# A change to a kernel

A Trainium2 kernel in raw Bass. Each change is traced through the code before it is run; then its result is given, and at the end why.

## The inputs

From the reference program:

~~~python
kernel_name = 'mk_metaformer_d1_conv_nchw512_r2_c18b30'
~~~

The reference program's inputs, by name, type and shape:

~~~text
x: float32 [8, 256, 32, 32]
L0_conv_qkv_w: float32 [768, 256, 1, 1]
L0_conv_agg_dw_w: float32 [768, 1, 5, 5]
L0_conv_agg_pw_w: float32 [768, 8, 1, 1]
L0_conv_proj_w: float32 [256, 512, 1, 1]
L0_conv_bn_gamma: float32 [256]
L0_conv_bn_beta: float32 [256]
L0_conv_bn_mean: float32 [256]
L0_conv_bn_var: float32 [256]
L0_ffn_router_w: float32 [11, 256]
L0_ffn_W1: float32 [6, 256, 341]
L0_ffn_b1: float32 [6, 341]
L0_ffn_W2: float32 [6, 341, 256]
L0_ffn_b2: float32 [6, 256]
~~~

## The kernel

This version passes the check below. Parts that the changes do not touch are left out, as marked.

~~~python
import numpy as np
from contextlib import ExitStack
import concourse.bass as bass
from concourse import mybir
F32 = mybir.dt.float32
F16 = mybir.dt.float16
U32 = mybir.dt.uint32
ALU = mybir.AluOpType
ACT = mybir.ActivationFunctionType
AX_X = mybir.AxisListType.X
P = 128
B, C, HH, WW = 8, 256, 32, 32
T = HH * WW
CT = C // P
QKV = 3 * C
QT = QKV // P
DIM = 8
TAPS = 5
E, F = 6, 341
FT = (E * F + P - 1) // P
NP_ = 11
CH = 512
NCH = T // CH
TT = T // P
HG = P // DIM
RD = P + HG
WB = 2
GB = 4
LAG = 3
STEP = CH // 2
X_SCALE, W_SCALE, G_SCALE = 256.0, 64.0, 16.0
LN_C_EPS, LN_T_EPS, ATT_EPS, BN_EPS = 1e-6, 1e-5, 1e-15, 1e-5
CENTER = (TAPS // 2) * TAPS + TAPS // 2
LAST_TAP = CENTER + 1
BASE_TAPS = [CENTER + TAPS, CENTER - TAPS, CENTER - 1, CENTER + 2 * TAPS, CENTER - 2 * TAPS, CENTER - 2]
PAIRS = (1, 2, 0)
def base_taps(s, m):
    return (0 if m in (2, 3) else len(BASE_TAPS)) if s == 0 else 3
def tap_order(s, pair):
    skip = BASE_TAPS[:base_taps(s, 2 * pair)] + [CENTER, LAST_TAP]
    return [CENTER] + [t for t in range(TAPS * TAPS) if t not in skip] + [LAST_TAP, None]
def tap_ops(s):
    return [(pair, tap, m) for pair in PAIRS for tap in tap_order(s, pair) for m in (2 * pair, 2 * pair + 1)]
def schedule():
    o = []
    given = set()
    waiting = []
    stream = [(s, f) for s in range(B) for f in range(NCH * FT)]
    todo = list(stream)
    unsplit = []
    def give(*items, n=1):
        for it in items:
            o.append(it)
            given.add(it)
            if it[0] in BANKED and n > 1:
                base(n)
    def base(n):
        o.extend(waiting[:n])
        del waiting[:n]
    def rest():
        base(len(waiting))
    def add_base(s, a):
        waiting.extend(("base", s, m, i) for m in (a, a + 1) for i in range(base_taps(s, m)))
    def second(k):
        s, n = stream[k]
        give(("second", s, n))
        if n % FT == FT - 1:
            give(("final", s, n // FT))
    def fill(k):
        for _ in range(k):
            if todo and ("low", todo[0][0], 1, CT - 1) in given and (("exp", todo[0][0]) in given or todo[0][1] < 2):
                i = len(stream) - len(todo)
                give(("ffn",) + todo.pop(0))
                while unsplit and ("exp", unsplit[0][0]) in given:
                    give(("gsplit",) + unsplit.pop(0))
                unsplit.append(stream[i])
                if i >= LAG:
                    second(i - LAG)
            base(1)
    def left(s):
        return sum(it[0] == s for it in todo)
    def qkv(s, m):
        return [("qkv", s, m, ch) for ch in range(NCH)]
    def agg(s, m):
        return [("agg", s, m, ch) for ch in range(NCH)]
    def norm_in(s):
        return [[("squares", s, 0, 0)], [("squares", s, 0, 1), ("sums", s, 0)],
                [], [("stats", s, 0), ("rnorm", s, 0)], [],
                [("rbc", s, 0, 0), ("rbc", s, 0, 1)], [("apply", s, 0, 0)], [("apply", s, 0, 1)]]
    def norm_out(s):
        return [[("high", s, 0, 0)], [("low", s, 0, 0), ("high", s, 0, 1)], [("low", s, 0, 1)]]
    give(("squares", 0, 0, 0), ("squares", 0, 0, 1), ("sums", 0, 0), ("weights", 0), ("stats", 0, 0), ("rnorm", 0, 0), ("rbc", 0, 0, 0), ("rbc", 0, 0, 1), ("apply", 0, 0, 0),
         ("apply", 0, 0, 1), ("weights", 1), ("high", 0, 0, 0), ("low", 0, 0, 0), ("high", 0, 0, 1), ("low", 0, 0, 1))
    give(*[it for m in range(2, QT) for it in qkv(0, m)])
    add_base(0, 2)
    add_base(0, 4)
    for j in range(B + 1):
        d, c, a, f = j < B, j >= 1, j + 1 < B, j + 2 < B
        new, nxt = j - 1, j + 1
        n = 3 if j == 0 else 1
        if c:
            give(*agg(new, 0), *agg(new, 1))
            fill(1)
            for t in range(TT):
                give(("att", new, 1, t))
                if t == 3:
                    fill(1)
                    give(("scale", new, 1, 0))
            give(("scale", new, 1, 1))
        if j == 0:
            for group in norm_in(1)[:2]:
                give(*group)
        if d:
            give(*qkv(j, 0), *qkv(j, 1), n=n)
            add_base(j, 0)
            if j == 0:
                for group in norm_in(1)[2:]:
                    give(*group, n=n)
        out = norm_out(nxt) if a else [[], [], []]
        toks = [("tok", j, t) for t in range(TT)] if d else []
        if c:
            fill(2)
            give(*[("back", new, 1, ch, g) for ch in range(NCH) for g in range(2)])
            fill(1)
            give(("proj", new, 0, 0), *out[0], *toks[:2])
            give(("proj", new, 0, 1), *toks[2:4])
            give(("proj", new, 1, 0), *out[1], *toks[4:6])
            give(("proj", new, 1, 1), *toks[6:])
        else:
            give(*out[0], *out[1])
        if c:
            give(*out[2])
            fill(1 if d else 2)
            give(("squares", new, 1, 0), ("squares", new, 1, 1), ("sums", new, 1))
        else:
            give(*out[2], *toks, n=n)
        if d:
            give(("relu_q", j, 0))
            give(("kv", j, 0, 0), ("kv", j, 0, 1), n=n)
            give(("mask", j, 0), ("relu_q", j, 1))
        if c:
            fill(1)
            give(("stats", new, 1), ("rnorm", new, 1))
            fill(1)
        if d:
            give(*[("att", j, 0, t) for t in range(4)], n=n)
        if c:
            fill(1 if d else 2)
            give(("rbc", new, 1, 0), ("rbc", new, 1, 1), ("apply", new, 1, 0), ("apply", new, 1, 1))
        if d:
            give(("scale", j, 0, 0))
            give(*[("att", j, 0, t) for t in range(4, TT)], n=n)
        if c:
            give(("high", new, 1, 0))
            fill(1 if d else 2)
            give(("high", new, 1, 1))
        if d:
            give(("scale", j, 0, 1))
        if c:
            give(("low", new, 1, 0), ("low", new, 1, 1))
            if a:
                give(*qkv(nxt, 2))
            give(("logits", new))
        if d:
            give(*[("back", j, 0, ch, g) for ch in range(NCH) for g in range(2)], n=n)
        if c:
            if a:
                give(*qkv(nxt, 3))
            else:
                fill(1)
            fill(left(new - 1) + 2)
            give(("exp", new))
        rest() if j == 0 else None
        if d:
            give(*agg(j, 2), *agg(j, 3))
            if a and c:
                add_base(nxt, 2)
        if j == 0:
            give(*qkv(1, 2), *qkv(1, 3))
            add_base(1, 2)
        if d:
            for group in norm_in(j + 2) if f else [[]] * 4:
                give(*group)
                fill(1)
            fill(1)
            give(*agg(j, 4))
            fill(1)
            give(*agg(j, 5))
            fill(1)
            if a:
                for m in (4, 5):
                    for it in qkv(nxt, m):
                        give(it)
                        fill(1)
                add_base(nxt, 4)
            else:
                fill(4)
            give(("kv", j, 1, 0))
            fill(2)
            give(("kv", j, 1, 1))
            fill(1)
            give(("mask", j, 1))
            while left(new) > KEEP and new >= 0:
                fill(1)
            if j == 0:
                rest()
    k = len(stream)
    fill(k)
    rest()
    give(("gsplit",) + stream[-1])
    for i in range(k - LAG, k):
        second(i)
    return o
KEEP = 9
BANKED = ("qkv", "agg", "kv", "stats", "rbc", "att", "back", "proj", "tok", "logits", "ffn")
ORDER = schedule()
FILL = {it: n for n, it in enumerate([it for it in ORDER if it[0] in BANKED])}
BASE_NO = {it[1:]: n + 1 for n, it in enumerate([it for it in ORDER if it[0] == "base"])}
def taps_before(s, pair):
    done = sum(len(tap_ops(i)) for i in range(s))
    return done + sum(2 * len(tap_order(s, p)) for p in PAIRS[:PAIRS.index(pair)])
def taps_done(s, pair):
    return taps_before(s, pair) + 2 * len(tap_order(s, pair))
def norm_before():
    runs = [(it[1], it[2]) for it in ORDER if it[0] == "squares" and it[3] == 0]
    return dict(zip(runs[1:], runs))
def sum_b_before():
    users, prev, table = {}, {}, {}
    for it in ORDER:
        if it[0] == "proj":
            prev, slots = dict(users), [it[3]]
        elif it[0] == "final":
            prev, slots = dict(users), range(CT)
        else:
            continue
        for m in slots:
            table[it[:2] + (it[2], m, it[0])] = prev.get(m)
            users[m] = (it[0], it[1], it[2])
    return table
NORM_BEFORE = norm_before()
SUM_B_BEFORE = sum_b_before()
def build(nc, x, w_qkv, w_dw, w_pw, w_proj, bn, bn_rows, w_router, w1, b1, w2, b2, parts, out):
    with ExitStack() as ctx:
        def sb(name, shape, dt=F32):
            return ctx.enter_context(nc.sbuf_tensor(name, shape, dt))
        def sem(name):
            return ctx.enter_context(nc.semaphore(name))
# ... lines 248 to 281 left out
        sum_b = sb("sum_b", [P, 2, CH])
        hb = sb("hb", [P, GB, CH])
        gh, gl = (sb(n, [P, GB, CH], F16) for n in ("gh", "gl"))
        st = [sb(f"st{i}", [P, 2, TT]) for i in range(2)]
        sv = [sb(f"sv{i}", [P, 4, TT]) for i in range(2)]
# ... lines 287 to 304 left out
        dacc = ctx.enter_context(nc.psum_tensor("dacc", [P, 2, T], F32))
        acc = ctx.enter_context(nc.psum_tensor("acc", [P, CT, CH], F32))
        wbk = [ctx.enter_context(nc.psum_tensor(f"wbk{i}", [P, CH], F32)) for i in range(WB)]
# ... lines 308 to 329 left out
        bank_drained = sem("bank_drained")
# ... lines 331 to 347 left out
        g_high = sem("g_high")
        g_scaled = sem("g_scaled")
        g_low = sem("g_low")
        summed_up = sem("summed_up")
        acc_drained = sem("acc_drained")
        out_made = sem("out_made")
# ... lines 354 to 356 left out
        NB = CT * NCH
        ROUTE = 13
        block = ctx.enter_context(nc.Block())
        def drained(it):
            return FILL[it] + 1
        def clip(tap):
            dy, dx = tap // TAPS - TAPS // 2, tap % TAPS - TAPS // 2
            oy, iy, ny = max(0, -dy), max(0, dy), HH - abs(dy)
            ox, ix, nx = max(0, -dx), max(0, dx), WW - abs(dx)
            return (slice(oy, oy + ny), slice(ox, ox + nx)), (slice(iy, iy + ny), slice(ix, ix + nx))
        @block.sync
        def _(sp):
# ... lines 369 to 376 left out
            for i in range(2):
                sp.dma_start(w2r[i], w2.rearrange("(i t p) n -> i p t n", p=P, i=2)[i]).then_inc(w2_loaded, 16)
            sp.dma_start(dww[:], w_dw.rearrange("(k p) n -> p k n", p=P)).then_inc(w_loaded, 16)
            for g in range(HG):
                sp.dma_start(pw[g * DIM:(g + 1) * DIM, :, :], w_pw.rearrange("i (m n) -> i m n", m=QT)
                             ).then_inc(w_loaded, 16)
            sp.dma_start(b2s[:], b2.rearrange("(k p) n -> p k n", p=P)).then_inc(w_loaded, 16)
            sp.dma_start(b1s[:], b1).then_inc(w_loaded, 16)
            sp.dma_start(pws[:], parts.rearrange("p (t n) -> p t n", n=NP_)).then_inc(w_loaded, 16)
            sp.wait_ge(weights_ready, 1)
            for i in range(2):
                sp.dma_start(yrs[i][:], x[i].rearrange("(k p) n -> p k n", p=P)).then_inc(yr_loaded, 16)
            for it in ORDER:
                if it[0] == "apply" and it[2:] == (0, CT - 1) and it[1] + 1 < B:
                    s = it[1]
                    sp.wait_ge(normed[0], s * 2 + 2)
                    sp.dma_start(xa[:], x[s + 1].rearrange("(k p) n -> p k n", p=P)).then_inc(x_loaded, 16)
                elif it[0] == "final":
                    s, c = it[1:]
                    yr = yrs[s % 2]
                    sp.wait_ge(out_made, s * NB + (c + 1) * CT)
                    sp.dma_start(out[s, :, c * CH:(c + 1) * CH].rearrange("(k p) n -> p k n", p=P),
                                 yr[:, :, c * CH:(c + 1) * CH]).then_inc(out_stored, 16)
                    if c == NCH - 1 and s + 2 < B:
                        sp.wait_ge(out_stored, (s + 1) * (16 * NCH))
                        sp.dma_start(yr[:], x[s + 2].rearrange("(k p) n -> p k n", p=P)).then_inc(yr_loaded, 16)
            sp.wait_ge(out_stored, B * NCH * 16)
        @block.tensor
        def _(pe):
            pe.wait_ge(wq_loaded, 16)
            pe.wait_ge(mean_made, 1)
            for dst, lo, hi in ((wbk[0][:, :], 0, CH), (wbk[1][:, 0:QKV - CH], CH, QKV)):
                for k in range(CT):
                    last = nc.tensor.matmul(dst, mean_w[:], wqr[:, k, lo:hi], start=(k == 0), stop=(k == CT - 1))
            last.then_inc(q_means, 1)
            pe.wait_ge(w1_loaded, 32)
            af = dacc[:].rearrange("p a (b n) -> p (a b) n", n=CH)
            for n in range(FT * P // CH):
                for k in range(CT):
                    nc.tensor.matmul(af[:, n, :], mean_w[:], w1r[:, k, n * CH:(n + 1) * CH],
                                     start=(k == 0), stop=(k == CT - 1))
            for k in range(CT):
                last = nc.tensor.matmul(acc[:, 0, 0:NP_], mean_w[:], rws[:, k, :], start=(k == 0), stop=(k == CT - 1))
            last.then_inc(w1_means, 1)
            pe.wait_ge(q_centred, 4)
            pe.wait_ge(consts_made, 1)
            def split_product(dst, wh, wl, dh, dl, m, c):
                parts = [(w, d, k) for w, d in ((wh, dh), (wh, dl), (wl, dh)) for k in range(CT)]
                for i, (w, d, k) in enumerate(parts):
                    last = nc.tensor.matmul(dst, w[:, k, m * P:(m + 1) * P], d[:, k, c * CH:(c + 1) * CH],
                                            start=(i == 0), stop=(i == len(parts) - 1))
                return last
            def second(s, f):
                c, t = f // FT, f % FT
                pe.wait_ge(g_low, s * (NCH * FT) + (f + 1))
                for m in range(CT):
                    if t == 0 and s + c > 0:
                        pe.wait_ge(acc_drained, (s * NCH + c - 1) * CT + (m + 1))
                    for i, (w, d) in enumerate(((w2h, gh), (w2h, gl), (w2l, gh))):
                        last = nc.tensor.matmul(acc[:, m, :], w[:, t, m * P:(m + 1) * P], d[:, f % GB, :],
                                                start=(t == 0 and i == 0), stop=(t == FT - 1 and i == 2),
                                                skip_group_check=True)
                if t == FT - 1:
                    last.then_inc(summed_up, 1)
            for it in ORDER:
                what, s = it[:2]
                if what == "second":
                    second(s, it[2])
                    continue
                if what not in BANKED:
                    continue
                n = FILL[it]
                if n >= WB:
                    pe.wait_ge(bank_drained, n - WB + 1)
                b = wbk[n % WB]
                if what == "qkv":
                    m, c = it[2:]
                    if m == 2 and c == 0:
                        pe.wait_ge(low_made[0], s * 2 + 2)
                        if s == 0:
                            pe.wait_ge(q_split, 1)
                    last = split_product(b[:], wqh, wql, xh, xl, m, c)
                elif what == "agg":
                    m, c = it[2:]
                    if m % 2 == 0 and c == 0:
                        if m == 2 and s == 0:
                            pe.wait_ge(weights_ready, 1)
                        pe.wait_ge(taps, taps_done(s, m // 2))
                    if m < 2:
                        last = nc.tensor.matmul(b[:], pw[:, m, :], dwo[:, m, c * CH:(c + 1) * CH],
                                                start=True, stop=True)
                    else:
                        for i in range(CH // P):
                            o = c * CH + i * P
                            last = nc.tensor.matmul(b[:, i * P:(i + 1) * P], dwo[:, m, o:o + P], pw[:, m, :],
                                                    start=True, stop=True)
                elif what == "tok":
                    t = it[2]
                    if t == 0:
                        pe.wait_ge(bank_drained, drained(("qkv", s, 5, NCH - 1)))
                    for i in range(4):
                        last = nc.tensor.transpose(b[:, i * P:(i + 1) * P], qkvs[:, 2 + i, t * P:(t + 1) * P], ident[:])
                elif what == "kv":
                    h, g = it[2:]
                    if g == 0:
                        pe.wait_ge(bank_drained, drained(("agg", s, 5, NCH - 1) if h else ("tok", s, TT - 1)))
                    for t in range(TT):
                        last = nc.tensor.matmul(b[:, 0:P + 1], kt[:, t, g, :], vt[:, t, g, 0:P + 1],
                                                start=(t == 0), stop=(t == TT - 1))
                elif what == "att":
                    h, t = it[2:]
                    if t == 0:
                        pe.wait_ge(kvm_made[h], s * 4 + 4)
                        if h == 0:
                            pe.wait_ge(q_relued, s * 2 + 2)
                        else:
                            pe.wait_ge(bank_drained, drained(("agg", s, 1, NCH - 1)))
                    for g in range(2):
                        last = nc.tensor.matmul(b[:, g * RD:(g + 1) * RD], qr[:, g, t * P:(t + 1) * P],
                                                kvm[:, g, :], start=True, stop=True)
                elif what == "back":
                    h, c, g = it[2:]
                    if g == 0:
                        pe.wait_ge(att_scaled[h], s * 2 + (c + 1))
                    for i in range(CH // P):
                        last = nc.tensor.transpose(b[:, i * P:(i + 1) * P], kt[:, c * (CH // P) + i, g, :], ident[:])
                elif what == "proj":
                    c, m = it[2:]
                    if m == 0:
                        pe.wait_ge(bank_drained, drained(("back", s, 1, c, 1)))
                    for k in range(2 * CT):
                        last = nc.tensor.matmul(b[:], wp[:, k, m * P:(m + 1) * P],
                                                (ac, qr)[k // CT][:, k % CT, c * CH:(c + 1) * CH],
                                                start=(k == 0), stop=(k == 2 * CT - 1))
                elif what == "stats":
                    L = it[2]
                    for q in range(2):
                        pe.wait_ge(summed[L], s * 2 + (q + 1))
                        data = rb[:, :] if q == 0 else nrm[:, 0, :]
                        for t in range(TT):
                            last = nc.tensor.matmul(b[:, q * STEP + t:q * STEP + t + P], data[:, t * P:(t + 1) * P],
                                                    mean_w[:], start=True, stop=True)
                elif what == "rbc":
# ... lines 520 to 522 left out
                    for t in range(c * (CH // P), (c + 1) * (CH // P)):
                        o = (t - c * (CH // P)) * P
                        last = nc.tensor.matmul(b[:, o:o + P], sv[L][:, 3, t:t + 1].to_broadcast([P, P]), spread[:],
                                                start=True, stop=True)
                elif what == "logits":
                    pe.wait_ge(high_made[1], s * 2 + 2)
                    for k in range(CT):
                        last = nc.tensor.matmul(b[:, 0:NP_], us[:, k:k + 1].to_broadcast([P, P]), rws[:, k, :],
                                                start=(k == 0), stop=(k == CT - 1))
                elif what == "ffn":
                    f = it[2]
                    if f == 0:
                        pe.wait_ge(low_made[1], s * 2 + 2)
                    last = split_product(b[:], w1h, w1l, ths[s % 2], tls[s % 2], f % FT, f // FT)
                last.then_inc(bank_filled, 1)
        @block.scalar
        def _(act):
            act.wait_ge(consts_made, 1)
            def sum_b_free(it, m):
                prev = SUM_B_BEFORE[it[:2] + (it[2], m, it[0])]
                if prev:
                    act.wait_ge(y_made if prev[0] == "proj" else out_made, prev[1] * NB + prev[2] * CT + m + 1)
            for it in ORDER:
                what, s = it[:2]
                if what == "weights":
                    if s == 0:
                        act.wait_ge(q_centred, 4)
                        nc.scalar.activation(wqh[:], wqr, ACT.Copy, scale=W_SCALE).then_inc(q_high, 1)
                        act.wait_ge(setup_dve, 2)
                        nc.scalar.activation(bnr[:, 1, :], bnr[:, 1, :], ACT.Sqrt).then_inc(bn_root, 1)
                        nc.scalar.activation(bnc[:, 3, :], bnc[:, 3, :], ACT.Sqrt).then_inc(bn_root, 1)
                    else:
                        act.wait_ge(w1_centred, 4)
                        nc.scalar.activation(w1h[:], w1r, ACT.Copy, scale=W_SCALE).then_inc(w_high, 1)
                        act.wait_ge(w2_loaded, 32)
                        for i in range(2):
                            nc.scalar.activation(w2h[:, i * (FT // 2):(i + 1) * (FT // 2)], w2r[i], ACT.Copy,
                                                 scale=W_SCALE).then_inc(w_high, 1)
                    continue
                if what == "base":
                    m, i = it[2:]
                    x3 = qkvs[:, m, :].rearrange("p (y x) -> p y x", x=WW)
                    w = dww[:, m, BASE_TAPS[i]:BASE_TAPS[i] + 1]
                    if i == 0:
                        if s == 0:
                            act.wait_ge(weights_ready, 1)
                        act.wait_ge(bank_drained, drained(("qkv", s, m, NCH - 1)))
                        (oy, ox), (iy, ix) = clip(BASE_TAPS[0])
                        d3 = dwo[:, m, :].rearrange("p (y x) -> p y x", x=WW)
                        ins = nc.scalar.activation(d3[:, oy, :], x3[:, iy, :], ACT.Copy, scale=w)
                    else:
                        if BASE_NO[s, m, i] > 2:
                            act.wait_ge(tap_added, BASE_NO[s, m, i] - 2)
                        ins = nc.scalar.activation(tapb[:, i % 2, :], qkvs[:, m, :], ACT.Copy, scale=w)
                    ins.then_inc(tap_scaled, 1)
                    continue
                if what == "high":
                    L, m = it[2:]
                    act.wait_ge(normed[L], s * 2 + (m + 1))
                    if L == 0:
                        nc.scalar.activation(xh[:, m, :], nrm[:, m, :], ACT.Copy).then_inc(high_made[0], 1)
                    else:
                        nc.scalar.activation(ths[s % 2][:, m, :], nrm[:, m, :], ACT.Copy,
                                             accum_out=us[:, m:m + 1]).then_inc(high_made[1], 1)
                    continue
                if what == "gsplit":
                    f = it[2]
                    if f == 0:
                        act.wait_ge(route, s * ROUTE + ROUTE)
                    act.wait_ge(bank_drained, drained(("ffn", s, f)))
                    w = ewg[s % 2][:, f % FT:f % FT + 1]
                    nc.scalar.activation(gh[:, f % GB, :], hb[:, f % GB, :], ACT.Copy, scale=w).then_inc(g_high, 1)
                    nc.scalar.activation(hb[:, f % GB, :], hb[:, f % GB, :], ACT.Copy, scale=w).then_inc(g_scaled, 1)
                    continue
                if what == "squares":
                    L, m = it[2:]
                    if m == 0:
                        if L == 0:
                            act.wait_ge(x_loaded, s * 16 + 16)
                        else:
                            act.wait_ge(y_made, s * NB + NB)
                        if (s, L) in NORM_BEFORE:
                            ps, pL = NORM_BEFORE[s, L]
                            act.wait_ge(low_made[pL], ps * 2 + 2)
                    nc.scalar.activation(nrm[:, m, :], (xa, yrs[s % 2])[L][:, m, :], ACT.Square
                                         ).then_inc(squared[L], 1)
                    continue
                if what == "relu_q":
                    g = it[2]
                    act.wait_ge(bank_drained, drained(("qkv", s, g, NCH - 1)))
                    nc.scalar.activation(qr[:, g, :], qkvs[:, g, :], ACT.Relu).then_inc(q_relued, 1)
                    continue
                if what == "exp":
                    act.wait_ge(max_made, s + 1)
                    nc.scalar.activation(ex[:, 0:NP_], lg[:, 0:NP_], ACT.Exp, bias=rt[:, 0:1],
                                         accum_out=rt[:, 1:2]).then_inc(exp_made, 1)
                    nc.scalar.activation(rt[:, 2:4], mx[:, 0:2], ACT.Exp, bias=rt[:, 0:1]).then_inc(exp_made, 1)
                    continue
                if what == "final":
                    c = it[2]
                    act.wait_ge(summed_up, s * NCH + (c + 1))
                    for m in range(CT):
                        sum_b_free(it, m)
                        nc.scalar.activation(sum_b[:, m, :], acc[:, m, :], ACT.Identity,
                                             scale=1.0 / (W_SCALE * G_SCALE),
                                             bias=obs[s % 2][:, m:m + 1]).then_inc(acc_drained, 1)
                    continue
                if what not in BANKED:
                    continue
                n = FILL[it]
                act.wait_ge(bank_filled, n + 1)
                b = wbk[n % WB]
                if what == "qkv":
                    m, c = it[2:]
                    if c == 0 and m % 2 == 0 and s > 0:
                        act.wait_ge(taps, taps_done(s - 1, m // 2))
                        if m == 0:
                            act.wait_ge(q_relued, s * 2)
                    last = nc.scalar.activation(qkvs[:, m, c * CH:(c + 1) * CH], b[:], ACT.Copy,
                                                scale=1.0 / (X_SCALE * W_SCALE))
                elif what == "agg":
                    m, c = it[2:]
                    tl = slice(c * (CH // P), (c + 1) * (CH // P))
                    bt = b[:].rearrange("p (t n) -> p t n", n=P)
                    if m < 2:
                        last = nc.scalar.activation(qr[:, m, c * CH:(c + 1) * CH], b[:], ACT.Relu)
                    elif m < 4:
                        last = nc.scalar.activation(kt[:, tl, m - 2, :], bt, ACT.Relu)
                    else:
                        last = nc.scalar.activation(vt[:, tl, m - 4, 0:P], bt, ACT.Copy)
                elif what == "tok":
                    t = it[2]
                    bt = b[:].rearrange("p (a g n) -> p a g n", a=2, g=2)
                    nc.scalar.activation(kt[:, t, :, :], bt[:, 0], ACT.Relu)
                    last = nc.scalar.activation(vt[:, t, :, 0:P], bt[:, 1], ACT.Copy)
                elif what == "kv":
                    last = nc.scalar.activation(kvr[:, it[3], :], b[:, 0:P + 1], ACT.Copy)
                elif what == "att":
                    t = it[3]
                    bt = b[:, 0:2 * RD].rearrange("p (g n) -> p g n", g=2)
                    nc.scalar.activation(kt[:, t, :, :], bt[:, :, 0:P], ACT.Copy)
                    last = nc.scalar.activation(den[:, t, :, :], bt[:, :, P:RD], ACT.Copy, bias=ATT_EPS)
                elif what == "back":
                    h, c, g = it[2:]
                    last = nc.scalar.activation((ac, qr)[h][:, g, c * CH:(c + 1) * CH], b[:], ACT.Copy)
                elif what == "proj":
                    sum_b_free(it, it[3])
                    last = nc.scalar.activation(sum_b[:, it[3], :], b[:], ACT.Identity, bias=pbias[:, it[3]:it[3] + 1])
                elif what == "stats":
                    bt = b[:].rearrange("p (q n) -> p q n", n=STEP)
                    last = nc.scalar.activation(st[it[2]][:], bt[:, :, 0:TT], ACT.Copy)
                elif what == "rbc":
                    L, c = it[2:]
                    last = nc.scalar.activation(rb[:, c * CH:(c + 1) * CH], b[:], ACT.Copy)
                elif what == "logits":
                    last = nc.scalar.activation(lg[:, 0:NP_], b[:, 0:NP_], ACT.Copy, scale=1.0 / (T * X_SCALE))
                elif what == "ffn":
                    f = it[2]
                    last = nc.scalar.activation(hb[:, f % GB, :], b[:], ACT.Gelu, bias=b1s[:, f % FT:f % FT + 1],
                                                scale=1.0 / (X_SCALE * W_SCALE))
                last.then_inc(bank_drained, 1)
        @block.gpsimd
        def _(pool):
            chain = [0]
            def after(ins):
                chain[0] += 1
                ins.then_inc(setup_pool, 1)
                pool.wait_ge(setup_pool, chain[0])
            nc.gpsimd.memset(mean_w[:], 1.0 / C).then_inc(mean_made, 1)
            after(nc.gpsimd.memset(ident[:], 0.0))
            after(nc.gpsimd.affine_select(out=ident[:], in_=ident[:], compare_op=ALU.not_equal, fill=1.0, base=0,
                                          pattern=[[-1, P]], channel_multiplier=1))
            for tile, w in ((blk[:].rearrange("p (h i) -> p h i", i=DIM), DIM), (hm[:].unsqueeze(2), 1)):
                after(nc.gpsimd.memset(tile, 1.0))
                after(nc.gpsimd.affine_select(out=tile, in_=tile, compare_op=ALU.is_ge, fill=0.0, base=0,
                                              pattern=[[-DIM, HG], [0, w]], channel_multiplier=1))
                after(nc.gpsimd.affine_select(out=tile, in_=tile, compare_op=ALU.is_ge, fill=0.0, base=DIM - 1,
                                              pattern=[[DIM, HG], [0, w]], channel_multiplier=-1))
            after(nc.gpsimd.memset(spread[:], 0.0))
            after(nc.gpsimd.affine_select(out=spread[:], in_=spread[:], compare_op=ALU.not_equal, fill=X_SCALE, base=0,
                                          pattern=[[-1, P]], channel_multiplier=1))
            after(nc.gpsimd.memset(mhalf[:], -0.5))
            after(nc.gpsimd.memset(lg[:], -3.0e38))
            after(nc.gpsimd.memset(vt[:, :, :, P:P + 2], 1.0))
            after(nc.gpsimd.iota(iota11[:], pattern=[[1, NP_]], base=0, channel_multiplier=0,
                                 allow_small_or_imprecise_dtypes=True))
            nc.gpsimd.memset(ex[:], 0.0).then_inc(consts_made, 1)
            def norm_sums(s, L):
                src = (xa, yrs[s % 2])[L]
                if L == 0:
                    pool.wait_ge(x_loaded, s * 16 + 16)
                else:
                    pool.wait_ge(y_made, s * NB + NB)
                nc.gpsimd.tensor_tensor(rb[:, :], src[:, 0, :], src[:, 1, :], ALU.add).then_inc(summed[L], 1)
                pool.wait_ge(squared[L], s * 2 + 2)
                nc.gpsimd.tensor_tensor(nrm[:, 0, :], nrm[:, 0, :], nrm[:, 1, :], ALU.add).then_inc(summed[L], 1)
            def norm_scale(s, L):
                pool.wait_ge(bank_drained, drained(("stats", s, L)))
                m, q = st[L][:, 0, :], st[L][:, 1, :]
                nc.gpsimd.tensor_tensor(sv[L][:, 0, :], m, m, ALU.mult).then_inc(ln_chain[L], 1)
                pool.wait_ge(ln_chain[L], s * 4 + 1)
                nc.gpsimd.tensor_tensor(sv[L][:, 1, :], q, sv[L][:, 0, :], ALU.subtract).then_inc(ln_chain[L], 1)
                pool.wait_ge(ln_chain[L], s * 4 + 2)
                pool.sem_inc(pool_gate, 1)
                nc.gpsimd.tensor_scalar(sv[L][:, 2, :], sv[L][:, 1, :], 1.0, (LN_C_EPS, LN_T_EPS)[L], ALU.mult, ALU.add
                                        ).then_inc(ln_chain[L], 1)
                pool.wait_ge(ln_chain[L], s * 4 + 3)
                nc.gpsimd.tensor_tensor(sv[L][:, 3, :], sv[L][:, 2, :], mhalf[:], ALU.pow).then_inc(ln_chain[L], 1)
            def norm_apply(s, L, m):
                src = (xa, yrs[s % 2])[L]
                pool.wait_ge(bank_drained, drained(("rbc", s, L, NCH - 1)))
                nc.gpsimd.tensor_tensor(nrm[:, m, :], src[:, m, :], rb[:, :], ALU.mult).then_inc(normed[L], 1)
            def lows(s, L, m):
                high, low = ((xh, xl), (ths[s % 2], tls[s % 2]))[L]
                pool.wait_ge(high_made[L], s * 2 + (m + 1))
                nc.gpsimd.tensor_tensor(low[:, m, :], nrm[:, m, :], high[:, m, :], ALU.subtract
                                        ).then_inc(low_made[L], 1)
            def mask_kv(s, h):
                pool.wait_ge(bank_drained, drained(("kv", s, h, 1)))
                pool.sem_inc(pool_gate, 1)
                for g in range(2):
                    nc.gpsimd.tensor_tensor(kvm[:, g, 0:P], kvr[:, g, 0:P], blk[:], ALU.mult).then_inc(kvm_made[h], 1)
                    nc.gpsimd.tensor_scalar(kvm[:, g, P:RD], hm[:], kvr[:, g, P:P + 1], 0.0, ALU.mult, ALU.add
                                            ).then_inc(kvm_made[h], 1)
            def scale_att(s, h, c):
                pool.wait_ge(rden_made[h], s * 2 + (c + 1))
                tl = slice(c * (CH // P), (c + 1) * (CH // P))
                v = kt[:, tl].rearrange("p t g (h i) -> p (t g h) i", i=DIM)
                r = den[:, tl].rearrange("p t g h -> p (t g h)").unsqueeze(2).to_broadcast([P, CH // P * 2 * HG, DIM])
                nc.gpsimd.tensor_tensor(v, v, r, ALU.mult).then_inc(att_scaled[h], 1)
            for it in ORDER:
# ... lines 754 to 756 left out
                elif what == "base":
                    m, i = it[2:]
                    no = BASE_NO[s, m, i]
                    pool.wait_ge(tap_scaled, no)
                    d3 = dwo[:, m, :].rearrange("p (y x) -> p y x", x=WW)
                    if i == 0:
                        pool.sem_inc(pool_gate, 1)
                        ins = nc.gpsimd.memset(d3[:, HH - 1:HH, :], 0.0)
                    else:
                        pool.wait_ge(tap_added, no - 1)
                        (oy, ox), (iy, ix) = clip(BASE_TAPS[i])
                        t3 = tapb[:, i % 2, :].rearrange("p (y x) -> p y x", x=WW)
                        ins = nc.gpsimd.tensor_tensor(d3[:, oy, ox], d3[:, oy, ox], t3[:, iy, ix], ALU.add)
                    ins.then_inc(tap_added, 1)
                elif what == "low":
                    lows(s, *it[2:])
                elif what == "rnorm":
                    norm_scale(s, it[2])
                elif what == "apply":
# ... lines 776 to 793 left out
                elif what == "gsplit":
                    f = it[2]
                    no = s * (NCH * FT) + (f + 1)
                    pool.wait_ge(g_scaled, no)
                    nc.gpsimd.tensor_tensor(gl[:, f % GB, :], hb[:, f % GB, :], gh[:, f % GB, :], ALU.subtract
                                            ).then_inc(g_low, 1)
        @block.vector
        def _(dve):
# ... lines 802 to 844 left out
            def rden_task(s, h, c):
                dve.wait_ge(bank_drained, drained(("att", s, h, (c + 1) * (CH // P) - 1)))
                tl = slice(c * (CH // P), (c + 1) * (CH // P))
                nc.vector.reciprocal(den[:, tl], den[:, tl]).then_inc(rden_made[h], 1)
            def max_task(s):
                dve.wait_ge(bank_drained, drained(("logits", s)))
                dve.sem_inc(dve_gate, 1)
                nc.vector.max(mx[:], lg[:]).then_inc(route, 1)
                dve.wait_ge(route, s * ROUTE + 1)
                dve.sem_inc(dve_gate, 1)
                nc.vector.max_index(ix[:], mx[:], lg[:]).then_inc(route, 1)
                nc.vector.tensor_scalar(rt[:, 0:1], mx[:, 0:1], -1.0, None, ALU.mult).then_inc(max_made, 1)
# ... lines 857 to 890 left out
            def small_task(what, s):
                if what[0] == "rden":
                    rden_task(s, what[1], what[2])
                elif what[0] == "max":
                    max_task(s)
                else:
                    route_task(s)
                    ew_task(s, s % 2)
            OF_LAST = {16: ("rden", 1, 0), 21: ("rden", 1, 1), 76: ("max",), 84: ("route",)}
            OF_THIS = {62: ("rden", 0, 0), 68: ("rden", 0, 1)}
            for s in range(B + 1):
# ... lines 902 to 905 left out
                for n, (pair, tap, m) in enumerate(tap_ops(s)):
                    if n in OF_LAST and s > 0:
                        small_task(OF_LAST[n], s - 1)
                    if n in OF_THIS:
                        small_task(OF_THIS[n], s)
                    no = taps_before(s, PAIRS[0]) + n
                    a3 = dacc[:, m % 2, :].rearrange("p (y x) -> p y x", x=WW)
                    o3 = dwo[:, m, :].rearrange("p (y x) -> p y x", x=WW)
                    i3 = qkvs[:, m, :].rearrange("p (y x) -> p y x", x=WW)
                    if no > 1:
                        dve.wait_ge(taps, no - 1)
                    if tap is None:
                        ins = nc.vector.tensor_copy(o3[:, :, WW - 1:WW], a3[:, :, WW - 1:WW])
                    elif tap == CENTER:
                        w = dww[:, m, tap:tap + 1]
                        if base_taps(s, m):
                            dve.wait_ge(tap_added, BASE_NO[s, m, base_taps(s, m) - 1])
                            ins = nc.vector.scalar_tensor_tensor(out=dacc[:, m % 2, :], in0=qkvs[:, m, :], scalar=w,
                                                                 in1=dwo[:, m, :], op0=ALU.mult, op1=ALU.add)
                        else:
                            dve.wait_ge(bank_drained, drained(("qkv", s, m, NCH - 1)))
                            ins = nc.vector.tensor_scalar(dacc[:, m % 2, :], qkvs[:, m, :], w, None, ALU.mult)
                    else:
                        (oy, ox), (jy, jx) = clip(tap)
                        dst = o3 if tap == LAST_TAP else a3
                        ins = nc.vector.scalar_tensor_tensor(
                            out=dst[:, oy, ox], in0=i3[:, jy, jx], scalar=dww[:, m, tap:tap + 1],
# ... lines 933 to 949 left out
def kernel(x, L0_conv_qkv_w, L0_conv_agg_dw_w, L0_conv_agg_pw_w, L0_conv_proj_w, L0_conv_bn_gamma, L0_conv_bn_beta,
# ... lines 951 to 953 left out
    def by_part(a):
        a = np.asarray(a)
        return a.reshape(C // DIM, 3, DIM, -1).transpose(1, 0, 2, 3).reshape(QKV, -1)
# ... lines 957 to 981 left out
    args = [nc.dram_tensor(n, a.shape, F32, kind="ExternalInput").ap() for n, a in arrays.items()]
    out = nc.dram_tensor("out", (B, C, T), F32, kind="ExternalOutput").ap()
# ... lines 984 to 987 left out
~~~

## The check

Each version is built for the chip and then run in the instruction-level simulator with its race detector on. The run must end, and the outputs must be finite and agree with the reference within bounds. A version can fail by a data race, a semaphore race, a deadlock, NaN or inf, wrong values, a read of memory that it has not written, or a refusal by the build. The simulator fills memory that was never written with NaN and refuses most reads of bytes that still belong to an earlier tile.

## Change 1, to the kernel above

~~~diff
--- before.py
+++ after.py
@@ -26,7 +26,7 @@
 RD = P + HG
 WB = 2
 GB = 4
-LAG = 3
+LAG = 4
 STEP = CH // 2
 X_SCALE, W_SCALE, G_SCALE = 256.0, 64.0, 16.0
 LN_C_EPS, LN_T_EPS, ATT_EPS, BN_EPS = 1e-6, 1e-5, 1e-15, 1e-5
@@ -85,7 +85,7 @@
         return [("agg", s, m, ch) for ch in range(NCH)]
     def norm_in(s):
         return [[("squares", s, 0, 0)], [("squares", s, 0, 1), ("sums", s, 0)],
-                [], [("stats", s, 0), ("rnorm", s, 0)], [],
+                [], [("stats", s, 0), ("rnorm", s, 0)], [], [],
                 [("rbc", s, 0, 0), ("rbc", s, 0, 1)], [("apply", s, 0, 0)], [("apply", s, 0, 1)]]
     def norm_out(s):
         return [[("high", s, 0, 0)], [("low", s, 0, 0), ("high", s, 0, 1)], [("low", s, 0, 1)]]
@@ -103,8 +103,9 @@
             fill(1)
             for t in range(TT):
                 give(("att", new, 1, t))
+                if t in (2, 5):
+                    fill(1)
                 if t == 3:
-                    fill(1)
                     give(("scale", new, 1, 0))
             give(("scale", new, 1, 1))
         if j == 0:
@@ -119,8 +120,10 @@
         out = norm_out(nxt) if a else [[], [], []]
         toks = [("tok", j, t) for t in range(TT)] if d else []
         if c:
-            fill(2)
-            give(*[("back", new, 1, ch, g) for ch in range(NCH) for g in range(2)])
+            fill(1)
+            give(("back", new, 1, 0, 0), ("back", new, 1, 0, 1))
+            fill(1)
+            give(("back", new, 1, 1, 0), ("back", new, 1, 1, 1))
             fill(1)
             give(("proj", new, 0, 0), *out[0], *toks[:2])
             give(("proj", new, 0, 1), *toks[2:4])
@@ -160,10 +163,10 @@
             give(("low", new, 1, 0), ("low", new, 1, 1))
             if a:
                 give(*qkv(nxt, 2))
-            give(("logits", new))
         if d:
             give(*[("back", j, 0, ch, g) for ch in range(NCH) for g in range(2)], n=n)
         if c:
+            give(("logits", new))
             if a:
                 give(*qkv(nxt, 3))
             else:
@@ -179,7 +182,7 @@
             give(*qkv(1, 2), *qkv(1, 3))
             add_base(1, 2)
         if d:
-            for group in norm_in(j + 2) if f else [[]] * 4:
+            for group in norm_in(j + 2) if f else [[]] * 5:
                 give(*group)
                 fill(1)
             fill(1)
@@ -436,8 +439,7 @@
                         last = nc.tensor.matmul(acc[:, m, :], w[:, t, m * P:(m + 1) * P], d[:, f % GB, :],
                                                 start=(t == 0 and i == 0), stop=(t == FT - 1 and i == 2),
                                                 skip_group_check=True)
-                if t == FT - 1:
-                    last.then_inc(summed_up, 1)
+                last.then_inc(summed_up, 1)
             for it in ORDER:
                 what, s = it[:2]
                 if what == "second":
@@ -590,6 +592,9 @@
                     if f == 0:
                         act.wait_ge(route, s * ROUTE + ROUTE)
                     act.wait_ge(bank_drained, drained(("ffn", s, f)))
+                    no = s * (NCH * FT) + f
+                    if no >= GB:
+                        act.wait_ge(summed_up, no - GB + 1)
                     w = ewg[s % 2][:, f % FT:f % FT + 1]
                     nc.scalar.activation(gh[:, f % GB, :], hb[:, f % GB, :], ACT.Copy, scale=w).then_inc(g_high, 1)
                     nc.scalar.activation(hb[:, f % GB, :], hb[:, f % GB, :], ACT.Copy, scale=w).then_inc(g_scaled, 1)
@@ -620,7 +625,7 @@
                     continue
                 if what == "final":
                     c = it[2]
-                    act.wait_ge(summed_up, s * NCH + (c + 1))
+                    act.wait_ge(summed_up, (s * NCH + c + 1) * FT)
                     for m in range(CT):
                         sum_b_free(it, m)
                         nc.scalar.activation(sum_b[:, m, :], acc[:, m, :], ACT.Identity,
@@ -678,6 +683,9 @@
                     last = nc.scalar.activation(lg[:, 0:NP_], b[:, 0:NP_], ACT.Copy, scale=1.0 / (T * X_SCALE))
                 elif what == "ffn":
                     f = it[2]
+                    no = s * (NCH * FT) + f
+                    if no >= GB:
+                        act.wait_ge(g_low, no - GB + 1)
                     last = nc.scalar.activation(hb[:, f % GB, :], b[:], ACT.Gelu, bias=b1s[:, f % FT:f % FT + 1],
                                                 scale=1.0 / (X_SCALE * W_SCALE))
                 last.then_inc(bank_drained, 1)
~~~

### Trace

1. Hunks in order.
 - `LAG = 4`: distance from `ffn` to `second` in ORDER; touches gh, gl, hb (GB = 4 slots) and acc.
 - `norm_in` gains an empty group: one more `fill(1)` in the tail loop.
 - `att` loop: a fill at t = 2 and t = 5 in place of t = 3.
 - `back(new, 1, …)` is split by a `fill(1)`; the total of fills there is unchanged.
 - `logits` moves behind `back(j, 0, …)`; touches bank parity, lg, us.
 - `[[]] * 5`: the matching empty groups for late j.
 - `summed_up` now rises once per `second`.
 - `gsplit` on ACT waits `summed_up` for `no - GB + 1`.
 - `final` waits `(s * NCH + c + 1) * FT`.
 - `ffn` drain on ACT waits `g_low` for `no - GB + 1`.

2. Constants. FT = (2046 + 127) // 128 = 16, NCH = 2, so 32 ffn items per sample and 256 in total. 32 is a multiple of GB, so `f % GB` equals the global index modulo 4. Global index i is used below.

3. Ring order in `fill`. Trip i gives `ffn` i, then `gsplit` of everything unsplit whose `exp` is given, normally i-1, then `second(i - 4)`. First trips: ffn 0 and ffn 1 may come before `exp(0)`. Trip 2 gives ffn 2, then gsplit 0 and 1. Trip 3 gives ffn 3 and gsplit 2. Trip 4 gives ffn 4, gsplit 3, second 0. Trip 5 gives ffn 5, gsplit 4, second 1.

4. Is hb free when ffn 4 drains? Slot 0 was last read by the pool line `tensor_tensor(gl[...], hb[...], gh[...])` of item 0. `second` 0 now follows ffn 4 on PE, so PE order no longer proves that read finished. The added `act.wait_ge(g_low, no - GB + 1)` asks for 1 at no = 4, which is item 0's `then_inc(g_low, 1)`. For general i it asks for i-3 increments, covering gsplit i-4. The slot is protected by that line.

5. Can that new wait block forever? gsplit i-4 must precede ffn i in ORDER. The worst place is the sample boundary: ffn (s,0) emits gsplit (s-1,31), and ffn (s,1) emits none, since `exp(s)` is absent. At ffn (s,2), splits up to i-3 are already given; the wait needs i-4 = (s-1,30). At ffn (s,3), trip (s,2) has given (s,0) and (s,1). The producer is always earlier.

6. gh and gl reuse. gsplit no writes slot no % 4, read by second no-4. The wait `summed_up >= no - 3` is met by seconds 0 to no-4. gsplit i-1 occurs in trip i and needs second i-5, given in trip i-1. At trip (s,2) two splits, i-2 and i-1, need seconds i-6 and i-5, both given. The tail: trip 255 gives second 251; gsplit 255 after `rest()` needs summed_up 252, which is second 251. Then seconds 252 to 255 follow. The gl write is behind `pool.wait_ge(g_scaled, no)`, whose increment follows the ACT wait, so it is ordered too.

7. Does the increment cover both m halves? `last.then_inc(summed_up, 1)` stands outside `for m in range(CT)`, on the last matmul of m = 1. The Trainium skill states that matmuls start and complete in program order, so all six are complete. One increment per call, 256 at the end.

8. `final`: s = 0, c = 0 needs 16, met by second f = 15; c = 1 needs 32; s = 7, c = 1 needs (14 + 1 + 1) * 16 = 256. Each is given directly after its `second`. The next t = 0 waits `acc_drained` for (s*NCH + c - 1)*CT + m + 1: for s = 0, c = 1 that is 1 and 2, which the preceding `final` supplies. With start on m's own bank, the two acc slots are 512 fp32 each, separate banks.

9. PE `second(i - 4)` waits `g_low >= i - 3`, meaning gsplit i-4; by step 5 that is given earlier. It does not depend on route of the current sample until trip (s,4), when (s,0) has been split.

10. Route. gsplit (s,0) waits `route >= 13(s + 1)`, produced by DVE at n = 84 of sample s+1. It is emitted only after `exp(s)`, which already waits for max at n = 76. Taps 76 to 84 lie in pair 2 (46 to 91 for s > 0, as each pair has 2 * 23 ops), whose CENTER waits were passed at 46 and 47. The interior of `route_task` is left out; its inputs are not moved.

11. Logits later. Does DVE starve? max at n = 76 follows rden at 62 and 68. `back(j,0)` needs `att_scaled[0]`, which needs those rdens, not max. So `back` completes, then logits, then max, then `exp`. No cycle. us is next written by `high(new + 1, 1)`, on ACT after ACT drained logits, so the PE read is over. For j = 8 the item is still given, since `if c` holds; for j = 0 it is absent as before.

12. Base taps: are they emitted soon enough after the fill changes? Fills before `exp` with c and d are 1 + 2 + 3 + 5 = 11, plus at least 2; `base(1)` runs on each even when no ffn is ready. From exp to the end the while loop tops up to 32 - 2 - 9 = 21 ffns. After `add_base(nxt, 4)` come 2 + 1 + 2 = 5 fills, then at least six in the next trip before `scale(j,0,0)`, which needs the six bases of pair 2. Up to `exp`, about 10 fills after `add_base(j, 0)` empty what remained, so base(nxt,2) gets 9 or more fills before it is needed. FIFO order keeps BASE_NO valid.

13. Att loop: could the fill at t = 2 block ACT before att 3? The items there are leftovers of new-1, f about 23 to 31, never f = 0; their route count is met. Fill at t = 5 follows `scale(new,1,0)` on pool, which waits rden at n = 16, dependent only on att 3 and taps of pair 1. ACT's wait on `g_low` there targets an earlier pool item. It closes.

14. Split back: c = 0 waits `att_scaled` s*2 + 1, c = 1 waits s*2 + 2; both scales stand earlier in pool order. qr columns are written after all att(new,1) matmuls on PE, which precede back. tok rewrites kt only after `bank_filled` of tok, behind the back transposes on PE.

15. Moved `final`: final (s-1,1) now falls at trip (s,3), still after `exp(s)`. It reads `obs[(s-1) % 2]`; `route_task(s)` uses s as its sample, with `ew_task(s, s % 2)`, the other parity. sum_b is guarded by SUM_B_BEFORE, recomputed from ORDER. The sync queue reloads yr after `out_stored`, well before proj of s+1. `ew_task` and `route_task` are left out and not guessed at.

16. Empty norm groups. `norm_in(1)[:2]` and `[2:]` still cover all groups; an empty `give()` does nothing. rb and nrm users keep their mutual order.

17. Bank numbering: FILL is rebuilt from ORDER, and each PE fill waits `bank_drained` n - 1 while ACT waits `bank_filled` n + 1. Parity changes carry no hidden slot.

18. Forecast: no fault was found. The riskiest new access is the ffn 4 style overwrite of hb, whose old implicit order LAG = 4 removes; `act.wait_ge(g_low, no - GB + 1)` closes it, and its producer always lies earlier in ORDER. The remaining doubt is the left-out lines around the pool and vector tasks. The version is expected to pass.

Verdict before the run: it passes the check (chance of passing: 88 in 100).

### Result

The version passed the check. It also gave the right result on a Trainium2 chip.

## Why change 1 passed

A near version failed with a data race:

~~~text
RaceCondition: Single-core race (core 0)
WRITE(gh) without proper synchronization with prior op READ(gh) which is PE instruction #5478, but this WRITE is only synchronized with PE instructions through #5472.
Prior Instruction I-6934 :  PE Matmult out=[dt.float32@acc_set+512:[[1024, 128], [1, 512]]] in=[dt.float16@gh_set+1536:[[2048, 128], [1, 512]], dt.float16@w2l_set+2944:[[4096, 128], [1, 128]]] start_tensor_calc=False stop_tensor_calc=False tile_size=(128, 128) tile_position=(0, 0) 
[cut]
~~~

From that version to this one:

~~~diff
--- before.py
+++ after.py
@@ -440,6 +440,5 @@
                                                 start=(t == 0 and i == 0), stop=(t == FT - 1 and i == 2),
                                                 skip_group_check=True)
-                if t == FT - 1:
-                    last.then_inc(summed_up, 1)
+                last.then_inc(summed_up, 1)
             for it in ORDER:
                 what, s = it[:2]
@@ -594,4 +593,7 @@
                         act.wait_ge(route, s * ROUTE + ROUTE)
                     act.wait_ge(bank_drained, drained(("ffn", s, f)))
+                    no = s * (NCH * FT) + f
+                    if no >= GB:
+                        act.wait_ge(summed_up, no - GB + 1)
                     w = ewg[s % 2][:, f % FT:f % FT + 1]
                     nc.scalar.activation(gh[:, f % GB, :], hb[:, f % GB, :], ACT.Copy, scale=w).then_inc(g_high, 1)
@@ -624,5 +626,5 @@
                 if what == "final":
                     c = it[2]
-                    act.wait_ge(summed_up, s * NCH + (c + 1))
+                    act.wait_ge(summed_up, (s * NCH + c + 1) * FT)
                     for m in range(CT):
                         sum_b_free(it, m)
~~~

The weak place is reuse of a `gh` slot. `gsplit` item no overwrites the slot read by `second` item no-4. Usually `gsplit` i-1 stands in trip i, after ACT has drained `ffn` i, which PE issues after `second` i-5; in-order matmul completion, stated by the Trainium skill, then covers the read. The tail lacks this: `second` 251 follows `ffn` 255, the last banked item, and `gsplit` 255 follows no later drain.

The near version raced there. `gh_set+1536` is slot 3; `w2l_set+2944` = 11*256 + 128 gives t = 11, m = 1, as in item 251 (f = 27). A count of all PE matmuls and transposes gives 5502, and the 24 of `second` 252 to 255 leave #5478 as item 251's last and #5472 as `ffn` 255's last. Identifying the writer as `gsplit` 255 is an inference, since the message is cut.

Here `last.then_inc(summed_up, 1)` rises per `second`, and `act.wait_ge(summed_up, no - GB + 1)` asks for 252. The `final` threshold is rescaled by `FT`. The deciding rule, that a slot's readers must be ordered before its next write, comes from the message; the slot and order counts come from the code. With `LAG = 3`, `second` 251 preceded `ffn` 255, so the `bank_drained` wait sufficed.

The trace in hindsight. The forecast was right. Step 6 decided it: it names the tail, "gsplit 255 after `rest()` needs summed_up 252, which is second 251", and 255 - 4 + 1 = 252 agrees. Recounts of the 256 items, the 46 tap operations per pair, the 11 fills and the `final` thresholds 16, 32 and 256 hold. Step 18 ranks the `hb` overwrite as riskiest; the near run shows the `gh` write as the one that failed, and step 6 had closed it without saying that the other trips are covered by a later drain. Steps 10 and 15 touch left-out `route_task` and `ew_task`; the pass settles them for the check, and the chip run gave a right result.

To carry over. When a software-pipeline lag grows to the ring depth, check each slot's last reader against its next writer at the tail of the schedule too, where no later drained item supplies the order by accident.
